# Two mixture-of-experts feed-forward passes around a selective-scan block

A Trainium2 kernel in raw Bass, and a series of changes to it. Each change is traced through the code, then its result is given.

`timetable` simulates engine clocks and returns a list, `steps`, with `scalar_weighs`, `scalar_rounds` and `scalar_splits` beside it; each engine's program walks that list and emits the branches that are its own. Sixteen positions of eight experts with four chunks each give 512 slots, and a slot runs gate product, `silu`, up product, `h` (the in-place product in `HB`) and `down`. Most experts are weighted into a `YE` slot and added to the residual by DMA; "turned" experts are computed transposed, weighted with rows loaded into `YE`, summed in `AT` and transposed back by `t_tr`. Order between engines comes only from semaphore counts such as `v_h`, `m_dn`, `c_acc` and `v_ts`, and `Waits` emits a wait on one when its value exceeds the one already passed.

## The inputs

The reference program's inputs, by name, type and shape:

~~~text
L0_attn_x: float32 [4, 1024, 128]
L0_attn_W_in: float32 [128, 512]
L0_attn_conv_w: float32 [256, 4]
L0_attn_conv_b: float32 [256]
L0_attn_W_x: float32 [256, 96]
L0_attn_W_dt: float32 [64, 256]
L0_attn_b_dt: float32 [256]
L0_attn_A_log: float32 [256, 16]
L0_attn_D_param: float32 [256]
L0_attn_W_out: float32 [256, 128]
L0_ffn_w_router: float32 [128, 8]
L0_ffn_w_gating: float32 [128, 8]
L0_ffn_w_gate: float32 [8, 128, 512]
L0_ffn_w_up: float32 [8, 128, 512]
L0_ffn_w_down: float32 [8, 512, 128]
~~~

## The kernel

This version passes the check below. Parts that the changes do not touch are left out, as marked.

~~~python
from contextlib import ExitStack
import numpy as np
import concourse.bass as bass
from concourse import mybir
ALU = mybir.AluOpType
ACT = mybir.ActivationFunctionType
AX = mybir.AxisListType
F32 = mybir.dt.float32
F32R = mybir.dt.float32r
P = 128
T = 512
NT = 8
SUB = T // P
E = 8
FC = 4
SLOTS = E * FC
NS = 16
RT = 64
LAG = 2
AHEAD = 2
NH = LAG + AHEAD + 2
XR = 5
NA = 3
NG = AHEAD + 1
NB = 4 - NG
HR = 4
YR = 2
BR = 3
WARM = (T, T, T // 2)
EPS_LN = 1e-5
EPS_CW = 1e-9
ORDER = [(0, 0), (0, 1), (0, 2), (0, 3), (1, 0), (0, 4), (1, 1), (0, 5), (1, 2), (0, 6), (0, 7), (1, 3), (1, 4), (1, 5), (1, 6), (1, 7)]
NPOS = len(ORDER)
ENDS = (0, NPOS - 1)
POSITION = {kt: p for p, kt in enumerate(ORDER)}
PREP = 8
LATER = 8
LOADR = 2
LATE = 24
LEAD = 1.4
LAST = 2
FIRST = 2.0
CALM = 1.0
EVERY = 3
SOONER = NS // 2
LATEST = 0.2
SIGNAL = {"pe": .14, "v": .12, "a": .15, "p": .1}
BURST = 2
HURRY = 0
QUICK = [("x2", NT - 1)]
FIRST_BY_VECTOR = (2, 3, 1)
SPARE = 1.0
SUMMED_LATE = 8
SUMMED_LAST = 4.5
TURN_SUMMED = 1.0
LANDED = 5.5
MARGIN = 0.0
SETTLED = 2.0
SUMMED = 10.0
SETS = (32, 33, 34)
STORED = 7.0
LOADED = 8.0
WEIGH = 0.6
TURNS = {0: range(2, 6), 1: range(1, 5), 14: range(3, 8), 15: range(0, 7)}
EASY = 0.4
SPLIT = 2
SPLITS = {0: range(2, 6), 1: range(1, 5), 14: range(3, 8), 15: range(0, 7)}
TURNED = [p * E + e for p in TURNS for e in TURNS[p]]
SPLIT_EXPERTS = [p * E + e for p in SPLITS for e in SPLITS[p]]
TURN_BEGINS = {p * E + TURNS[p][0]: p for p in TURNS}
TURN_ENDS = {p * E + TURNS[p][-1]: p for p in TURNS}
TURN_SUMS = {p * E + TURNS[p][-1]: p for p in TURNS if p == NPOS - 1}
TURNED_SLOTS = {g * FC + c: k * FC + c for k, g in enumerate(SPLIT_EXPERTS) for c in range(FC)}
PAIR = FC // 2
PAIRS = (64,448)
MERGED = [i for i in range(0, NPOS * SLOTS, 2) if PAIRS[0] <= i < PAIRS[1]]
H_DONE = [i + 1 - sum(m < i for m in MERGED) for i in range(NPOS * SLOTS)]
BUFFERED = [g for g in range(NPOS * E) if not (g % E == E - 1 and g // E in ENDS)]
BY_TRANSFER = [g for g in BUFFERED if g not in TURN_BEGINS and g not in TURN_SUMS]
HI_RING = 2
LOW_PAIRS = [i for i in MERGED if i in TURNED_SLOTS]
LOW_DONE = {i: n + 1 - sum(m < i for m in LOW_PAIRS) for i, n in TURNED_SLOTS.items()}
BEGIN_LATER = 3
TURN_LATER = 2
WEIGHED_LATER = {g: BEGIN_LATER if g in TURN_BEGINS else TURN_LATER for g in TURNED if g not in TURN_ENDS}
ROWS = 4.0
def timetable():
# ... lines 88 to 91 left out
    def step(*what, after=0.0, **work):
        steps.append(what)
        for e, c in work.items():
            clock[e] = max(clock[e], after) + c
            after = clock[e] + SIGNAL[e]
        return after
    def give(b, sem, value, at):
        free.append((at, b, (sem, value)))
        free.sort(key=lambda f: f[0])
    def until(at):
        while clock["pe"] < at:
            yield False
    def until_v(at):
        while max(clock["v"], clock["pe"]) < at:
            yield False
    def take():
        while not free or free[0][0] > clock["pe"]:
            yield False
        return free.pop(0)[1:]
# ... lines 111 to 115 left out
    def rows_of_x():
        while xn["lock"] or clock["pe"] < xn["at"]:
            yield False
        xn["lock"] = True
# ... lines 120 to 173 left out
        at = step("p_cw", p, after=at, v=.35)
        if p in TURNS:
            streams["rows"] = weights_rows(p, at)
    def weigh(g):
        if g in TURNED:
            moved = {"p": .9} if g in BY_TRANSFER else {}
            at = step("acc", g, after=clock["pe"] + SIGNAL["pe"], v=.61, **moved)
            weighed_at[g] = at + 5.0
            if g in TURN_SUMS:
                at = step("t_sum", g, after=at, v=.61) + TURN_SUMMED
            elif g in TURN_ENDS:
                at += SUMMED_LATE if g % E < E - 1 else SUMMED_LAST
            if g in TURN_ENDS:
                streams["turn"] = turn_back(TURN_ENDS[g], at)
            return at
        if g % E < E - 1 or g // E not in ENDS:
            if clock["a"] < clock["pe"] + WEIGH:
                scalar_weighs.add(g)
            work = {"a": 1.1} if g in scalar_weighs else {"v": .61}
# ... lines 193 to 196 left out
    def weights_rows(p, at):
        yield from until(at + ROWS)
        bk = yield from take()
        at = step("cw_t", p, bk, after=at, pe=.15, a=.3)
        give(bk[0], "a_ct", list(TURNS).index(p) + 1, at)
        step("cw_store", p)
        rows_at[p] = at + 1.0
    def turn_back(p, at):
        yield from until(at)
        while clock["pe"] + .7 < max(weighed_at.values()):
            yield False
        bk = yield from take()
        at = step("t_tr", p, bk, after=at, pe=.5)
        yield from until_v(max(at, max(weighed_at.values())))
        turned_at[p] = at = step("t_add", p, bk[0], after=at, v=.61)
        give(bk[0], "v_at", list(TURNS).index(p) + 1, at)
# ... lines 213 to 291 left out
    def decays(must=False):
        m = decayed[0]
        if m < NT * NS and m // NS in dt_at and m + BURST <= done[0] + NA and (must or (
                dt_at[m // NS] < clock["pe"] + .5 and clock["a"] < clock["pe"] + CALM)):
            at = step("s_da", m, after=dt_at[m // NS], a=2.56 + 1.24 * BURST)
            for k in range(BURST):
                decay_at[m + k] = at
            decayed[0] = m + BURST
    def calm():
        while clock["a"] > clock["pe"] + CALM:
            yield False
    def bc_loads(upto):
        while loaded[0] < upto and loaded[0] // NS in stored:
            step("bc_load", loaded[0])
            loaded[0] += 1
    def scans(t):
        def enter(n):
            step("s_b", t, n, v=1.17)
# ... lines 310 to 352 left out
    def run(gen):
        for _ in gen:
            clock["pe"] += .2
# ... lines 356 to 369 left out
    def advance(k):
        if k not in streams:
            return None
        w = next(streams[k], "end")
        if w == "end":
            del streams[k]
        return w
# ... lines 377 to 390 left out
    def side(but=None):
        mamba_streams()
        for k in ("rows", "turn", "tail", "prep", "closing"):
            while k != but and advance(k) is True:
                pass
        decays()
        turn[0] += 1
        if HURRY and "scans" not in streams and not begun["scans"]:
            advance("before")
        elif "scans" in streams and (haste or turn[0] % (EVERY if passed[0] < SOONER else 1) == 0):
            advance("before")
        fill(clock["pe"] + LEAD + 1.0)
    def fill(at):
        while clock["v"] + SPARE < at:
            mamba_streams()
            if advance("scans") is not True and advance("before") is not True:
                break
    def finish(k, there=lambda: False):
        while k in streams and not there():
            advance(k)
            if k in streams and not there():
                side(k)
                clock["pe"] += .3
# ... lines 414 to 423 left out
    def gate_of(i):
        at = step("first_g", i, after=sil_at.get(i - NG, 0.0), pe=.69)
        sil_at[i] = step("silu", i, after=at, a=.52)
# ... lines 427 to 443 left out
    def low(i):
        if i in hi_at and i not in lows:
            n = 2 if i in LOW_PAIRS else 1
            lows.update(range(i, i + n))
            step("h_lo", i, n, after=hi_at[i + n - 1], v=.07 + .53 * n)
    def split(i):
        if clock["a"] < clock["pe"] + EASY:
            scalar_splits.add(i)
            at = step("wd_hi", i, a=.31)
        else:
            at = step("wd_hi", i, v=.2)
        return at
    def gates(i):
        if i + AHEAD < total and i + AHEAD != FC:
            gate_of(i + AHEAD)
            side()
    def rounds(i):
        if i in TURNED_SLOTS:
            high(i)
        else:
            low(i - 1)
    def ups(i):
        fill(sil_at[i])
        u_at[i] = step("first", i, after=h_at.get(i - 2, 0.0), pe=.69)
        if i in MERGED:
            side()
            return
        n = 2 if i - 1 in MERGED else 1
        clock["v"] = max(clock["v"], u_at[i], sil_at[i]) + .08 + .53 * n
        steps.append(("h", i + 1 - n, n))
        for k in range(i + 1 - n, i + 1):
            h_at[k] = clock["v"] + SIGNAL["v"]
        for k in range(i + 1 - n, i + 1):
            rounds(k)
        if n == 2:
            for k in range(i + 1 - n, i + 1):
                low(k)
        side()
    def downs(i):
        nonlocal nd
        p, r = divmod(i, SLOTS)
        if i >= LAG:
            step("down", i - LAG, after=h_at[i - LAG], pe=.7 if i - LAG in TURNED_SLOTS else .9)
            nd += 1
            if i + AHEAD == FC:
                gate_of(i + AHEAD)
            if nd // FC - 1 in WEIGHED_LATER and nd % FC == WEIGHED_LATER[nd // FC - 1]:
                if nd % SLOTS // FC == 1:
                    finish("prep")
                weigh(nd // FC - 1)
            m = nd + SPLIT
            if m % PAIR == 0 and m in TURNED_SLOTS:
                split_at[m] = split(m)
                if m not in scalar_splits:
                    step("wd_lo", m, v=.4)
            m -= 1
            if m in scalar_splits:
                step("wd_lo", m, after=split_at[m], v=.35)
            row_loads()
            if nd % SLOTS == 0:
                streams["tail"] = tail(nd // SLOTS - 1)
            elif nd % FC == 0:
                if nd % SLOTS == FC and nd // FC - 1 not in TURNED:
                    finish("prep")
                if nd // FC - 1 not in WEIGHED_LATER:
                    weigh(nd // FC - 1)
        if p == 0:
            e = (r + 1) // 4 + 1
            if r % 4 == 3 and 3 <= e < E:
                step("w_split", e, (0,), a=.6, v=.7)
            e = r // 4 + 1
            if e < E and r % 4 == (0 if e < 3 else 1):
                step("w_split", e, (0, 1) if e < 3 else (1,), a=.6, v=.7)
                if e + 3 < E:
                    step("w_load", e + 3)
            if r == 6:
                step("small_load")
        if i in SETS:
            step("set", SETS.index(i), v=1.4)
        if r >= LOADR and p + 1 < NPOS and ORDER[p + 1][0] == 0:
            t = ORDER[p + 1][1]
            if t >= XR and t not in asked_x and t - XR in stored_out:
                asked_x.add(t)
                loaded_x[t] = max(clock["pe"], stored_out[t - XR] + STORED) + LOADED
                step("x_load", t)
        if p + 1 < NPOS and r >= (PREP if p != 1 else LATER) and p + 1 not in prepared:
            kind, t = ORDER[p + 1]
            if kind == 1 and r == LATE:
                while t not in x2:
                    side()
                    clock["pe"] += .3
            if kind == 0 or t in x2:
                prepared.add(p + 1)
                streams["prep"] = prep(p + 1)
        if r == SLOTS - 3:
            finish("prep", lambda: p + 1 in inputs)
        side()
    for i in range(0, total, 2):
        if i in MERGED:
            gates(i)
            ups(i)
            ups(i + 1)
            gates(i + 1)
            downs(i)
            downs(i + 1)
        else:
            for k in (i, i + 1):
                gates(k)
                ups(k)
                downs(k)
    finish("turn")
    for i in range(nd, total):
        step("down", i, pe=.9)
    run(tail(NPOS - 1))
    return steps, scalar_weighs, scalar_rounds, scalar_splits
class Waits:
    def __init__(self, engine):
        self.engine, self.passed = engine, {}
    def wait_ge(self, sem, value):
        if self.passed.get(id(sem), 0) < value:
            self.passed[id(sem)] = value
            self.engine.wait_ge(sem, value)
def macaron_program(nc, x, W_in, conv_w, conv_b, W_x, W_dt, b_dt, A_log, D_param, W_out,
# ... lines 567 to 570 left out
    with ExitStack() as ctx:
        def sb(name, shape, dt=F32):
            return ctx.enter_context(nc.sbuf_tensor(name, shape, dt))
        WG = sb("WG", [P, 2, E, T], F32R)
        WU = sb("WU", [P, 2, E, T], F32R)
        WD = sb("WD", [P, E, FC, P])
        WI = sb("WI", [P, 2, T], F32R)
        WX = sb("WX", [P, 2, 96])
        WT = sb("WT", [P, 2, 256], F32R)
        WO = sb("WO", [P, 2, P])
        WR = sb("WR", [P, 16])
        CON = sb("CON", [P, P])
        cw_t = sb("cw_t", [P, 2, 4])
        cb_t = sb("cb_t", [P, 2])
        bdt_t = sb("bdt_t", [P, 2])
        d_t = sb("d_t", [P, 2])
        aneg = sb("aneg", [P, 2, NS])
        XT = sb("XT", [P, XR, SUB, P])
        XN = sb("XN", [P, SUB, P])
        WRH = sb("WRH", [P, 2, 32], F32R)
        LR = sb("LR", [P, P])
        LT = sb("LT", [P, SUB, 32])
        XH = sb("XH", [P, 2, 2, T], F32R)
        YE = sb("YE", [P, YR, SUB, P])
        at_hb = nc.sbuf_base
        HB = sb("HB", [P, NH, T])
        HL = nc.alloc_sbuf_tensor_at("HL", [P, NH, T], F32R, offset=at_hb)
        HI = sb("HI", [P, HI_RING, T], F32R)
        WDS = sb("WDS", [P, 2, 2, PAIR, P], F32R)
        AT = sb("AT", [P, T])
        CWD = nc.dram_tensor("CWD", [len(TURNS), SUB * E, P], F32).ap()
        nm = sb("nm", [P, SUB])
        sums = sb("sums", [P, SUB])
# ... lines 604 to 610 left out
        eps = sb("eps", [P, 2])
        lg = sb("lg", [P, SUB, 3, E])
        mx = sb("mx", [P, SUB, 2])
        z4 = sb("z4", [P, SUB, 3, 4])
        z2 = sb("z2", [P, SUB, 3, 2])
        zz = sb("zz", [P, SUB, 3])
        CW = sb("CW", [P, 2, SUB, E])
        sm = sb("sm", [P, SUB])
        BCD = nc.dram_tensor("BCD", [2, 2, NS, T], F32).ap()
        RM = sb("RM", [P, 2, T], F32R)
        DTI = RM[:, 1, :]
        BC = XN[:, :, :].rearrange("p j d -> p (j d)")
        BCB = sb("BCB", [P, BR, 2, T])
        XS = sb("XS", [P, 2, 2, T + 4])
        HT = sb("HT", [P, 2, 3])
        SZ = sb("SZ", [P, 2, 2, T])
        Y = sb("Y", [P, 2, 2, T])
        DX = sb("DX", [P, 2, 2, T + 1])
        DA = sb("DA", [P, NA, 2, T + 1])
        HS = sb("HS", [P, HR, 2, T + 8])
        car = sb("car", [P, 2, NS])
        PS = ctx.enter_context(nc.psum_tensor("PS", [P, 8, T], F32))
        ident = CON[:, 0:P]
        S = {}
        for n in ("c_small c_con c_wr c_acc c_y0 c_y1 c_bcd c_dt o_x init w_hi w_lo dv "
                  "m_ct m_at a_ct a_hh v_hh a_wd v_wh v_hl v_wd v_ts v_at c_ct c_cw0 c_cw1 c_cw2 m_g m_u m_dn m_tr m_lg m_win m_wx m_wt m_wo m_end v_end "
                  "a_ye a_sil a_sum a_mean a_sq a_xn a_car a_lr a_xh a_exp a_neg a_rmh a_win a_tap a_yc a_dbl a_abs a_relu a_sexp a_soft a_yd a_da "
                  "v_h v_mx v_norm v_cw v_ye v_mset v_rm v_halo v_cv v_bc v_db v_sc v_hc v_yz v_x2 v_dt v_dx v_y v_wr v_lt v_xl v_ve v_nm v_xn "
                  "c_x0b m_tr0 v_mv a_sd v_x0 v_xh p_ve s_rs p_nm p_sub p_sm pl").split():
            S[n] = ctx.enter_context(nc.semaphore(n))
        for b in range(BR):
            S[f"c_bc{b}"] = ctx.enter_context(nc.semaphore(f"c_bc{b}"))
        for t in range(NT):
            S[f"c_x{t}"] = ctx.enter_context(nc.semaphore(f"c_x{t}"))
        for e in range(E):
            for k in "gud":
                S[f"c_w{k}{e}"] = ctx.enter_context(nc.semaphore(f"c_w{k}{e}"))
        NSMALL = 13
        def f32(ap):
            return ap.bitcast(F32)
        def bank(b):
            return PS[:, NG + 4 + b, :]
        stI = DA[:, 0, 0, 0:T]
        stT = DA[:, 0, 1, 192:448]
        def stage(e, k):
            return (HS[:, 0, k, 0:T], HS[:, 1, k, 0:T], HS[:, 2, k, 0:T], DX[:, 1, k, 0:T])[e % 4]
        def gate(i):
            return PS[:, i % NG, :]
        def up(i):
            return PS[:, NG + i % 2, :]
        def expert(g):
            return PS[:, NG + 2 + g % 2, :].rearrange("p (j d) -> p j d", j=SUB)
        LAST_EXPERT = NPOS * E - 1
        CUT = SUB - 1
        def part(g, j):
            if g == LAST_EXPERT and j >= CUT:
                return PS[:, (NPOS * SLOTS - 3) % NG, (j - CUT) * P:(j - CUT + 1) * P]
            return expert(g)[:, j, :]
        def first_half(b, h):
            return (bank(b) if h == 0 else up(1))[:, 0:T // 2]
        def turned(g):
            return PS[:, NG + 2 + g % 2, :]
        def buffer(g):
            return YE[:, BUFFERED.index(g) % YR, :, :]
        def flat(ap):
            return ap.rearrange("p j d -> p (j d)")
        def added_ahead(p):
            added_back = steps.index([s for s in steps if s[0] == "t_add" and s[1] == p][0])
            return sum(s[0] == "acc" and s[1] in BY_TRANSFER for s in steps[:added_back])
        def turned_back(p):
            return sum(k <= p for k in TURNS)
        def rows_loads(g):
            same = [k for k in TURNED if k <= g and (BUFFERED.index(k) - BUFFERED.index(g)) % YR == 0]
            return f"c_cw{BUFFERED.index(g) % YR}", 16 * len(same)
        def wait_high(eng, i):
            by_scalar = i in scalar_rounds
            same = [k for k in TURNED_SLOTS if k <= i and (k in scalar_rounds) == by_scalar]
            eng.wait_ge(S["a_hh" if by_scalar else "v_hh"], len(same))
        def wait_weights_high(eng, i):
            by_scalar = i in scalar_splits
            same = [k for k in TURNED_SLOTS if k <= i and k % PAIR == 0 and (k in scalar_splits) == by_scalar]
            eng.wait_ge(S["a_wd" if by_scalar else "v_wh"], len(same))
        def pair(i):
            return TURNED_SLOTS[i] // PAIR
        def wait_high_free(eng, i):
            n = TURNED_SLOTS[i]
            if n >= HI_RING:
                eng.wait_ge(S["m_dn"], [k for k in TURNED_SLOTS if TURNED_SLOTS[k] == n - HI_RING][0] + 1)
        def wait_weights_free(eng, i):
            n = TURNED_SLOTS[i]
            if n >= 2 * PAIR:
                eng.wait_ge(S["m_dn"], [k for k in TURNED_SLOTS if TURNED_SLOTS[k] == n - PAIR - 1][0] + 1)
        def added(g):
            return sum(k < g for k in BY_TRANSFER)
        def wait_weighed(eng, g):
            scalar = sum(k <= g for k in scalar_weighs)
            if g in scalar_weighs:
                eng.wait_ge(S["a_ye"], scalar)
            else:
                eng.wait_ge(S["v_ye"], g + 1 - scalar)
        def wait_position(eng, p):
            if p * E + E - 1 in TURNED:
                eng.wait_ge(S["v_at"], turned_back(p))
            elif p in ENDS:
                wait_weighed(eng, p * E + E - 1)
            else:
                eng.wait_ge(S["c_acc"], 16 * added(p * E + E))
                if p in TURNS:
                    eng.wait_ge(S["v_at"], turned_back(p))
        def wait_buffer(eng, g):
            u = BUFFERED.index(g)
            if u < YR:
                return
            last = BUFFERED[u - YR]
            if last in BY_TRANSFER:
                eng.wait_ge(S["c_acc"], 16 * added(last + 1))
            else:
                wait_weighed(eng, last)
        def carried(m):
            t, n = divmod(m, NS)
            return t // 2 * NS + n + 1
        def wait_count(eng, at):
            if at is not None:
                eng.wait_ge(S[at[0]], at[1])
        def wait_x(eng, what):
            kind, t = what
            if kind == "x":
                eng.wait_ge(S[f"c_x{t}"], 16)
            elif kind == "x1":
                wait_position(eng, POSITION[0, t])
            else:
                eng.wait_ge(S["v_x2"], t + 1)
        block = ctx.enter_context(nc.Block())
        @block.sync
        def _(sy):
            wt = Waits(sy)
            def w_load(e):
                if e >= 4:
                    wt.wait_ge(S["w_lo"], 2 * (e - 4) + 1)
                sy.dma_start(stage(e, 0), w_gate[e]).then_inc(S[f"c_wg{e}"], 16)
                if e >= 4:
                    wt.wait_ge(S["w_lo"], 2 * (e - 4) + 2)
                sy.dma_start(stage(e, 1), w_up[e]).then_inc(S[f"c_wu{e}"], 16)
                sy.dma_start(WD[:, e, :, :], w_down[e].rearrange("(c p) n -> p c n", p=P)).then_inc(S[f"c_wd{e}"], 16)
# ... lines 755 to 825 left out
        def _(pe):
            wt = Waits(pe)
            quick = {}
            def three(o, w, m, low, sem):
                pe.matmul(o, w[0], m[0], start=True, stop=False)
                pe.matmul(o, w[1], m[0], start=False, stop=False)
                wt.wait_ge(S[low[0]], low[1])
                pe.matmul(o, w[0], m[1], start=False, stop=True).then_inc(S[sem], 1)
            def idle_product(n=T):
                pe.matmul(PS[:, NG + 3, 0:n], eps[:, 0:1].broadcast_to([P, P]), eps[:, 0:1].broadcast_to([P, n]), start=True, stop=True)
# ... lines 836 to 842 left out
            for s in steps:
# ... lines 844 to 898 left out
                elif k == "first":
# ... lines 900 to 904 left out
                    if i >= 2:
                        wt.wait_ge(S["v_h"], H_DONE[i - 2])
                    cols = slice(c * P, (c + 1) * P)
                    three(up(i), (WU[:, 0, e, cols], WU[:, 1, e, cols]), (XH[:, p % 2, 0, :], XH[:, p % 2, 1, :]),
                          ("v_xl", p + 1), "m_u")
                elif k == "down":
# ... lines 911 to 916 left out
                    wt.wait_ge(S[f"c_wd{e}"], 16)
                    wt.wait_ge(S["v_h"], H_DONE[i])
                    if g in TURNED and i not in TURNED_SLOTS:
                        pe.matmul(turned(g), WD[:, e, c, :], HB[:, i % NH, :], start=c == 0, stop=c == FC - 1).then_inc(S["m_dn"], 1)
                        continue
                    if g in TURNED:
                        W = WDS[:, pair(i) % 2]
                        first = i // PAIR * PAIR
                        high = HI[:, TURNED_SLOTS[i] % HI_RING, :]
                        wait_weights_high(wt, first)
                        wait_high(wt, i)
                        pe.matmul(turned(g), W[:, 0, c % PAIR, :], high, start=c == 0, stop=False)
                        wt.wait_ge(S["v_wd"], pair(i) + 1)
                        pe.matmul(turned(g), W[:, 1, c % PAIR, :], high, start=False, stop=False)
                        wt.wait_ge(S["v_hl"], LOW_DONE[i])
                        pe.matmul(turned(g), W[:, 0, c % PAIR, :], HL[:, i % NH, :], start=False, stop=c == FC - 1).then_inc(S["m_dn"], 1)
                        continue
                    if g < LAST_EXPERT:
                        for j in range(SUB):
                            z = pe.matmul(part(g, j), HB[:, i % NH, j * P:(j + 1) * P], WD[:, e, c, :],
                                          start=c == 0 and j == 0, stop=c == FC - 1 and j == SUB - 1)
                        z.then_inc(S["m_dn"], 1)
                        continue
                    wt.wait_ge(S["a_sil"], NPOS * SLOTS - 2)
                    for j in range(CUT):
                        z = pe.matmul(part(g, j), HB[:, i % NH, j * P:(j + 1) * P], WD[:, e, c, :],
                                      start=c == 0 and j == 0, stop=c == FC - 1 and j == CUT - 1)
                    if c == FC - 1:
                        z.then_inc(S["m_end"], 1)
                        for k in range(FC):
                            for j in range(CUT, SUB):
                                z = pe.matmul(part(g, j), HB[:, (i - c + k) % NH, j * P:(j + 1) * P], WD[:, e, k, :],
                                              start=k == 0 and j == CUT, stop=k == FC - 1 and j == SUB - 1)
                        z.then_inc(S["m_end"], 1)
                elif k == "cw_t":
                    _, p, (b, at) = s
                    wait_count(wt, at)
                    wt.wait_ge(S["v_cw"], p + 1)
                    pe.transpose(bank(b)[0:SUB * E, 0:P], CW[:, p % 2, :, :].rearrange("p j e -> p (j e)"), ident).then_inc(S["m_ct"], 1)
                elif k == "t_tr":
                    _, p, (b, at) = s
                    wait_count(wt, at)
                    g = p * E + TURNS[p][-1]
                    if g in TURN_SUMS:
                        wt.wait_ge(S["v_ts"], 1)
                    else:
                        wt.wait_ge(S["c_acc"], 16 * added(g + 1))
                    for j in range(SUB):
                        z = pe.transpose(bank(b)[:, j * P:(j + 1) * P], AT[:, j * P:(j + 1) * P], ident)
                    z.then_inc(S["m_at"], 1)
                elif k == "b_in":
                    _, t, j, (b, at) = s
                    wait_count(wt, at)
                    wt.wait_ge(S["a_rmh"], t + 1)
# ... lines 971 to 973 left out
                elif k == "b_x":
# ... lines 975 to 977 left out
                    for j in range(2):
                        z = pe.matmul(bank(b)[0:96, :], WX[:, j, :], Y[:, t % 2, j, :], start=j == 0, stop=j == 1)
                    z.then_inc(S["m_wx"], 1)
                elif k == "b_dt":
                    _, t, j, (b, at) = s
# ... lines 983 to 985 left out
                    pe.matmul(bank(b), WT[:, 0, j * P:(j + 1) * P], DTI, start=True, stop=False)
                    pe.matmul(bank(b), WT[:, 1, j * P:(j + 1) * P], DTI, start=False, stop=True).then_inc(S["m_wt"], 1)
                elif k == "s_out":
                    _, t, (b, at) = s
                    wait_count(wt, at)
                    wt.wait_ge(S["v_yz"], t + 1)
                    for j in range(SUB):
                        for c in range(2):
                            z = pe.matmul(bank(b)[:, j * P:(j + 1) * P], Y[:, t % 2, c, j * P:(j + 1) * P], WO[:, c, :],
                                          start=c == 0, stop=c == 1)
                    z.then_inc(S["m_wo"], 1)
        @block.vector
        def _(v):
            wt = Waits(v)
            quick = 0
            v.memset(eps[:, 0:1], EPS_LN).then_inc(S["init"], 1)
            v.memset(mhalf[:, :], -0.5).then_inc(S["init"], 1)
            v.memset(DA[:, :, :, T], 1.0).then_inc(S["init"], 1)
            v.memset(DX[:, :, :, T], 0.0).then_inc(S["init"], 1)
            dv = 0
            def own(z):
                nonlocal dv
                z.then_inc(S["dv"], 1)
                dv += 1
            for s in steps:
# ... lines 1011 to 1028 left out
                elif k == "ln_first_x":
# ... lines 1030 to 1034 left out
                    v.scalar_tensor_tensor(out=nm[:, :], in0=mv[:, :, 0], scalar=-1.0, in1=rs[:, :], op0=ALU.mult,
                                           op1=ALU.mult).then_inc(S["v_nm"], 1)
                    for j in FIRST_BY_VECTOR:
                        v.tensor_scalar(XN[:, j, :], XT[:, b, j, :], mv[:, j, 0:1], rs[:, j:j + 1], ALU.subtract, ALU.mult
                                        ).then_inc(S["v_x0"], 1)
                elif k == "w_low":
                    wt.wait_ge(S["w_hi"], 1)
                    v.tensor_tensor(WG[:, 1, 0, :], stage(0, 0), f32(WG[:, 0, 0, :]), ALU.subtract).then_inc(S["w_lo"], 1)
                elif k == "p_xh" and s[1] == 0:
                    b = s[3]
# ... lines 1045 to 1066 left out
                elif k == "ln_quick_x":
                    _, q, b = s
                    wt.wait_ge(S["s_rs"], q + 1)
                    wt.wait_ge(S["a_xn"], q)
                    wt.wait_ge(S["m_tr"], q)
                    wt.wait_ge(S["c_bcd"], 16 * NT)
                    quick += 1
                    v.scalar_tensor_tensor(out=nm[:, :], in0=mv[:, :, 0], scalar=-1.0, in1=rs[:, :], op0=ALU.mult,
                                           op1=ALU.mult).then_inc(S["v_nm"], 1)
                    wt.wait_ge(S["v_nm"], quick + 1)
                    for j in range(2, SUB):
# ... lines 1078 to 1090 left out
                elif k == "p_cw":
# ... lines 1092 to 1095 left out
                    v.scalar_tensor_tensor(out=CW[:, p % 2, :, :], in0=lg[:, :, 2, :], scalar=0.5,
                                               in1=sm[:, :].unsqueeze(2).broadcast_to([P, SUB, E]), op0=ALU.mult, op1=ALU.mult).then_inc(S["v_cw"], 1)
                elif k == "acc" and s[1] in TURNED:
                    g = s[1]
                    sem, loads = rows_loads(g)
                    wt.wait_ge(S["m_dn"], FC * (g + 1))
                    wt.wait_ge(S[sem], loads)
                    if g in TURN_BEGINS and g // E > list(TURNS)[0]:
                        wt.wait_ge(S["m_at"], turned_back(g // E) - 1)
                    to = AT[:, :] if g in TURN_BEGINS else flat(buffer(g))
                    v.tensor_tensor(to, turned(g), flat(buffer(g)), ALU.mult).then_inc(S["v_ye"], 1)
                elif k == "t_sum":
                    g = s[1]
                    wait_weighed(wt, g)
                    wt.wait_ge(S["c_acc"], 16 * added(g))
                    v.tensor_tensor(AT[:, :], AT[:, :], flat(buffer(g)), ALU.add).then_inc(S["v_ts"], 1)
                elif k == "t_add":
                    _, p, b = s
                    X = flat(XT[:, ORDER[p][1] % XR, :, :])
                    wt.wait_ge(S["m_at"], turned_back(p))
                    wt.wait_ge(S["c_acc"], 16 * added_ahead(p))
                    v.tensor_tensor(X, X, bank(b), ALU.add).then_inc(S["v_at"], 1)
                elif k == "h_hi" and s[1] not in scalar_rounds:
                    i = s[1]
                    wait_high_free(wt, i)
                    wt.wait_ge(S["v_h"], H_DONE[i])
                    v.tensor_copy(HI[:, TURNED_SLOTS[i] % HI_RING, :], HB[:, i % NH, :]).then_inc(S["v_hh"], 1)
                elif k == "h_lo":
                    _, i, n = s
                    for k in range(i, i + n):
                        wait_high(wt, k)
                    q, r = i % NH, TURNED_SLOTS[i] % HI_RING
                    v.tensor_tensor(HL[:, q:q + n, :], HB[:, q:q + n, :], f32(HI[:, r:r + n, :]), ALU.subtract
                                    ).then_inc(S["v_hl"], 1)
                elif k == "wd_hi" and s[1] not in scalar_splits:
                    i = s[1]
                    c = i % FC
                    wait_weights_free(wt, i)
                    wt.wait_ge(S[f"c_wd{i // FC % E}"], 16)
                    v.tensor_copy(WDS[:, pair(i) % 2, 0], WD[:, i // FC % E, c:c + PAIR, :]).then_inc(S["v_wh"], 1)
                elif k == "wd_lo":
                    i = s[1]
                    c = i % FC
                    wait_weights_high(wt, i)
                    v.tensor_tensor(WDS[:, pair(i) % 2, 1], WD[:, i // FC % E, c:c + PAIR, :], f32(WDS[:, pair(i) % 2, 0]),
                                    ALU.subtract).then_inc(S["v_wd"], 1)
                elif k == "acc" and s[1] not in scalar_weighs:
                    g = s[1]
                    p, e = divmod(g, E)
                    last = g == LAST_EXPERT
                    if not last:
                        wt.wait_ge(S["m_dn"], FC * (g + 1))
                    wt.wait_ge(S["v_cw"], p + 1)
                    if e == E - 1 and p in ENDS:
                        wt.wait_ge(S["c_acc"], 16 * added(g))
                        if p in TURNS:
                            wt.wait_ge(S["v_at"], turned_back(p))
                        for j in range(SUB):
                            if last:
                                wt.wait_ge(S["m_end"], 1 + (j >= CUT))
                            X = XT[:, ORDER[p][1] % XR, j, :]
                            z = v.scalar_tensor_tensor(out=X, in0=part(g, j), scalar=CW[:, p % 2, j, e:e + 1], in1=X,
                                                       op0=ALU.mult, op1=ALU.add)
                            if last:
                                z.then_inc(S["v_end"], 1)
                        if not last:
                            z.then_inc(S["v_ye"], 1)
                    else:
                        wait_buffer(wt, g)
                        v.tensor_tensor(buffer(g), expert(g), CW[:, p % 2, :, e].unsqueeze(2).broadcast_to([P, SUB, P]),
                                        ALU.mult).then_inc(S["v_ye"], 1)
                elif k == "h":
                    _, i, n = s
                    H = HB[:, i % NH:i % NH + n, :]
                    wt.wait_ge(S["a_sil"], i + n)
                    wt.wait_ge(S["m_u"], i + n)
                    v.tensor_tensor(H, PS[:, NG + i % 2:NG + i % 2 + n, :], H, ALU.mult).then_inc(S["v_h"], 1)
                elif k == "w_split":
                    e = s[1]
                    for kk in s[2]:
                        W = (WG, WU)[kk]
                        wt.wait_ge(S["w_hi"], 2 * e + kk + 1)
                        wt.wait_ge(S[f"c_w{'gu'[kk]}{e}"], 16)
                        v.tensor_tensor(W[:, 1, e, :], stage(e, kk), f32(W[:, 0, e, :]), ALU.subtract).then_inc(S["w_lo"], 1)
                elif k == "r_split":
                    wt.wait_ge(S["c_wr"], 32)
# ... lines 1182 to 1184 left out
                    v.tensor_copy(WRH[:, 1, 0:16], f32(WRH[:, 0, 0:16]))
                    v.tensor_tensor(WRH[:, 1, 16:32], f32(WRH[:, 0, 0:16]), f32(WRH[:, 0, 0:16]), ALU.subtract).then_inc(S["v_wr"], 1)
                elif k == "set":
                    kk = s[1]
# ... lines 1189 to 1194 left out
                    else:
                        wt.wait_ge(S["a_neg"], 1)
                        v.tensor_scalar(aneg[:, :, :], aneg[:, :, :], -1.0, None, ALU.mult).then_inc(S["v_mset"], 1)
                elif k == "b_xl":
                    _, t, q, b = s
                    xs = XS[:, t % 2, :, :]
                    wt.wait_ge(S["a_rmh"], t + 1)
                    wt.wait_ge(S["m_tr"], q + 1)
                    v.tensor_tensor(RM[:, 1, :], bank(b), f32(RM[:, 0, :]), ALU.subtract).then_inc(S["v_rm"], 1)
                    if t >= 2:
                        wt.wait_ge(S["a_da"], (t - 1) * NS)
# ... lines 1206 to 1246 left out
                elif k == "s_b":
# ... lines 1248 to 1258 left out
                    v.tensor_tensor(HS[:, m % HR, :, 0:w], rows.unsqueeze(1).broadcast_to([P, 2, w]), DX[:, t % 2, :, 0:w],
                                    ALU.mult).then_inc(S["v_db"], 1)
                elif k == "s_scan":
                    _, t, n, j = s
# ... lines 1263 to 1268 left out
                    H = HS[:, m % HR, j, 0:w]
                    v.tensor_tensor_scan(H, DA[:, m % NA, j, 0:w], H, car[:, j, n:n + 1] if t % 2 else 0.0,
                                         ALU.mult, ALU.add).then_inc(S["v_sc"], 1)
                elif k == "s_hc":
                    _, t, n = s
                    m = t * NS + n
                    H = HS[:, m % HR, :, 0:T]
                    wt.wait_ge(S["v_sc"], 2 * m + 2)
                    wt.wait_ge(S[f"c_bc{m % BR}"], 16 * (m // BR + 1))
                    v.tensor_tensor(H, BCB[:, m % BR, 1, :].unsqueeze(1).broadcast_to([P, 2, T]), H, ALU.mult).then_inc(S["v_hc"], 1)
                elif k == "s_yz":
                    t = s[1]
# ... lines 1281 to 1284 left out
                    if t == NT - 1:
# ... lines 1286 to 1290 left out
                        wt.wait_ge(S["v_y"], LAST)
                    v.tensor_tensor(y, y, SZ[:, t % 2, :, :], ALU.mult).then_inc(S["v_yz"], 1)
                elif k == "s_add":
                    _, t, b = s
                    X = XT[:, t % XR, :, :].rearrange("p j d -> p (j d)")
                    wt.wait_ge(S["m_wo"], t + 1)
                    v.tensor_tensor(X, X, bank(b), ALU.add).then_inc(S["v_x2"], 1)
        @block.scalar
        def _(a):
            wt = Waits(a)
            quick = 0
            for s in steps:
                k = s[0]
                if k == "w_split":
                    e = s[1]
                    for kk in s[2]:
                        W = (WG, WU)[kk]
                        wt.wait_ge(S[f"c_w{'gu'[kk]}{e}"], 16)
                        a.activation(W[:, 0, e, :], stage(e, kk), ACT.Copy).then_inc(S["w_hi"], 1)
                elif k == "w_high":
                    wt.wait_ge(S["c_wg0"], 16)
                    a.activation(WG[:, 0, 0, :], stage(0, 0), ACT.Copy).then_inc(S["w_hi"], 1)
                elif k == "ln_first":
                    wt.wait_ge(S["init"], 1)
                    a.activation(eps[:, 1:2], eps[:, 0:1], ACT.Sqrt)
                    wt.wait_ge(S["v_mv"], 1)
                    a.activation(ve[:, :], mv[:, :, 1], ACT.Sqrt, bias=eps[:, 0:1]).then_inc(S["a_sd"], 1)
                elif k == "ln_first_x":
                    b = s[1]
                    wt.wait_ge(S["v_nm"], 1)
                    a.activation(XN[:, 0, :], XT[:, b, 0, :], ACT.Identity, bias=nm[:, 0:1], scale=rs[:, 0:1]).then_inc(S["a_xn"], 1)
                elif k == "p_xh" and s[1] == 0:
                    b = s[3]
                    wt.wait_ge(S["m_tr"], 1)
                    a.activation(XH[:, 0, 0, 0:T // 2], first_half(b, 0), ACT.Copy).then_inc(S["a_xh"], 1)
                elif k == "ln_quick_x":
# ... lines 1327 to 1353 left out
                elif k == "p_xh":
                    _, p, q, b = s
                    wt.wait_ge(S["m_tr"], q + 1)
                    if p >= 2:
                        wt.wait_ge(S["m_u"], (p - 1) * SLOTS)
                        wt.wait_ge(S["m_lg"], p - 1)
                    a.activation(XH[:, p % 2, 0, :], bank(b), ACT.Copy).then_inc(S["a_xh"], 1)
                elif k == "p_logits":
                    _, p, (b, at) = s
                    wt.wait_ge(S["m_lg"], p + 1)
                    if p:
                        wt.wait_ge(S["v_lt"], p)
                    if p - 1 in TURNS:
                        wt.wait_ge(S["c_ct"], 16 * turned_back(p - 1))
                    rows = bank(b)[0:32, :].rearrange("p (j q c) -> p q j c", j=SUB, q=SUB)
                    for q in range(SUB):
# ... lines 1370 to 1489 left out
            def own(z):
                nonlocal pl
                z.then_inc(S["pl"], 1)
                pl += 1
            def after_own():
                wt.wait_ge(S["pl"], pl)
# ... lines 1496 to 1567 left out
_INS = ['L0_attn_x', 'L0_attn_W_in', 'L0_attn_conv_w', 'L0_attn_conv_b', 'L0_attn_W_x', 'L0_attn_W_dt', 'L0_attn_b_dt',
        'L0_attn_A_log', 'L0_attn_D_param', 'L0_attn_W_out', 'L0_ffn_w_router', 'L0_ffn_w_gating', 'L0_ffn_w_gate',
        'L0_ffn_w_up', 'L0_ffn_w_down']
def _constants():
    return np.eye(P, dtype=np.float32)
def kernel(**inputs):
# ... lines 1574 to 1577 left out
    for name in _INS:
        a = np.ascontiguousarray(inputs[name])
        arrays[f"in_{name}_dram"] = a
        args.append(nc.dram_tensor(f"in_{name}_dram", a.shape, mybir.dt.from_np(a.dtype), kind="ExternalInput").ap())
    c = _constants()
    arrays["in_const_dram"] = c
    args.append(nc.dram_tensor("in_const_dram", c.shape, F32, kind="ExternalInput").ap())
    args.append(nc.dram_tensor("out_0_dram", (4, 1024, P), F32, kind="ExternalOutput").ap())
# ... lines 1586 to 1589 left out
~~~

## The check

Each version is built for the chip and then run in the instruction-level simulator with its race detector on. The run must end, and the outputs must be finite and agree with the reference within bounds. A version can fail by a data race (a PSUM bank conflict among them), a semaphore race, a deadlock, NaN or inf, wrong values, a read of memory that it has not written, or a refusal by the build. The simulator fills memory that was never written with NaN and refuses most reads of bytes that still belong to an earlier tile.

## Change 1, to the kernel above

~~~diff
--- before.py
+++ after.py
@@ -53,6 +53,7 @@
 SUMMED_LATE = 8
 SUMMED_LAST = 4.5
 TURN_SUMMED = 1.0
+LANDS = 0.5
 LANDED = 5.5
 MARGIN = 0.0
 SETTLED = 2.0
@@ -61,18 +62,19 @@
 STORED = 7.0
 LOADED = 8.0
 WEIGH = 0.6
-TURNS = {0: range(2, 6), 1: range(1, 5), 14: range(3, 8), 15: range(0, 7)}
-EASY = 0.4
+TURNS = {0: range(2, 6), 1: range(1, 5), 14: range(4, 8), 15: range(0, 7)}
+EASY = 0.8
 SPLIT = 2
-SPLITS = {0: range(2, 6), 1: range(1, 5), 14: range(3, 8), 15: range(0, 7)}
+SPLITS = {0: range(2, 6), 1: range(1, 5), 14: range(4, 8), 15: range(0, 7)}
 TURNED = [p * E + e for p in TURNS for e in TURNS[p]]
 SPLIT_EXPERTS = [p * E + e for p in SPLITS for e in SPLITS[p]]
 TURN_BEGINS = {p * E + TURNS[p][0]: p for p in TURNS}
 TURN_ENDS = {p * E + TURNS[p][-1]: p for p in TURNS}
-TURN_SUMS = {p * E + TURNS[p][-1]: p for p in TURNS if p == NPOS - 1}
+SUMMING = (NPOS - 2, NPOS - 1)
+TURN_SUMS = {p * E + TURNS[p][-1]: p for p in TURNS if p in SUMMING}
 TURNED_SLOTS = {g * FC + c: k * FC + c for k, g in enumerate(SPLIT_EXPERTS) for c in range(FC)}
 PAIR = FC // 2
-PAIRS = (64,448)
+PAIRS = (64,416)
 MERGED = [i for i in range(0, NPOS * SLOTS, 2) if PAIRS[0] <= i < PAIRS[1]]
 H_DONE = [i + 1 - sum(m < i for m in MERGED) for i in range(NPOS * SLOTS)]
 BUFFERED = [g for g in range(NPOS * E) if not (g % E == E - 1 and g // E in ENDS)]
@@ -180,7 +182,7 @@
             at = step("acc", g, after=clock["pe"] + SIGNAL["pe"], v=.61, **moved)
             weighed_at[g] = at + 5.0
             if g in TURN_SUMS:
-                at = step("t_sum", g, after=at, v=.61) + TURN_SUMMED
+                at = step("t_sum", g, after=max(at, weighed_at[g - 1] - LANDS), v=.61) + TURN_SUMMED
             elif g in TURN_ENDS:
                 at += SUMMED_LATE if g % E < E - 1 else SUMMED_LAST
             if g in TURN_ENDS:
@@ -724,6 +726,8 @@
             last = BUFFERED[u - YR]
             if last in BY_TRANSFER:
                 eng.wait_ge(S["c_acc"], 16 * added(last + 1))
+            elif last in TURN_SUMS:
+                eng.wait_ge(S["v_ts"], sum(k <= last for k in TURN_SUMS))
             else:
                 wait_weighed(eng, last)
         def carried(m):
@@ -958,7 +962,7 @@
                     wait_count(wt, at)
                     g = p * E + TURNS[p][-1]
                     if g in TURN_SUMS:
-                        wt.wait_ge(S["v_ts"], 1)
+                        wt.wait_ge(S["v_ts"], sum(k <= g for k in TURN_SUMS))
                     else:
                         wt.wait_ge(S["c_acc"], 16 * added(g + 1))
                     for j in range(SUB):
~~~

The change starts position 14's turned experts one later, gives that position its own `t_sum`, makes `v_ts` a running count in `wait_buffer` and `t_tr`, ends `PAIRS` at 416 and adjusts modelled times. Two things are to be checked: whether `wait_buffer` keeps a `YE` slot unwritten until `t_sum` has read it, and whether each `t_tr` reads `AT` only after its position's last addition.

`BUFFERED` leaves out experts 7 and 127, so expert 119 has index 118 and slot 118 % 2 = 0 of `YE`. Its `acc` writes that slot, and `t_sum` reads it in `v.tensor_tensor(AT[:, :], AT[:, :], flat(buffer(g)), ALU.add)`, which increments `v_ts`. The slot's next user is expert 121, index 120: `wait_buffer` finds `last` = 119 in `TURN_SUMS` and waits for `v_ts` at 1, the increment attached to that read. Expert 126 has the last index, 125, and no successor. The slot stays unwritten until it has been read.

Position 14 turns experts 116 to 119. `acc` of 116 writes `AT`, 117 and 118 are in `BY_TRANSFER`, and 119 is added by `t_sum` after `wt.wait_ge(S["c_acc"], 16 * added(g))`, which counts both transfers. Its `t_tr` waits for `v_ts` at 1, position 15's at 2, and the vector engine runs the two sums in that order. Expert 120 overwrites `AT` only at `m_at` 3, position 14's transpose. Each `t_tr` therefore reads its own finished sum.

Verdict: it passes the check.

Result: the version passed the check.

## Change 2, on top of change 1

~~~diff
--- before.py
+++ after.py
@@ -1002,6 +1002,7 @@
         def _(v):
             wt = Waits(v)
             quick = 0
+            v.memset(HB[:, 0, :], 0.0).then_inc(S["init"], 1)
             v.memset(eps[:, 0:1], EPS_LN).then_inc(S["init"], 1)
             v.memset(mhalf[:, :], -0.5).then_inc(S["init"], 1)
             v.memset(DA[:, :, :, T], 1.0).then_inc(S["init"], 1)
@@ -1122,14 +1123,12 @@
                 elif k == "h_hi" and s[1] not in scalar_rounds:
                     i = s[1]
                     wait_high_free(wt, i)
-                    wt.wait_ge(S["v_h"], H_DONE[i])
+                    wt.wait_ge(S["v_h"], i + 1)
                     v.tensor_copy(HI[:, TURNED_SLOTS[i] % HI_RING, :], HB[:, i % NH, :]).then_inc(S["v_hh"], 1)
                 elif k == "h_lo":
-                    _, i, n = s
-                    for k in range(i, i + n):
-                        wait_high(wt, k)
-                    q, r = i % NH, TURNED_SLOTS[i] % HI_RING
-                    v.tensor_tensor(HL[:, q:q + n, :], HB[:, q:q + n, :], f32(HI[:, r:r + n, :]), ALU.subtract
+                    i = s[1]
+                    wait_high(wt, i)
+                    v.tensor_tensor(HL[:, i % NH, :], HB[:, i % NH, :], f32(HI[:, TURNED_SLOTS[i] % HI_RING, :]), ALU.subtract
                                     ).then_inc(S["v_hl"], 1)
                 elif k == "wd_hi" and s[1] not in scalar_splits:
                     i = s[1]
@@ -1168,12 +1167,12 @@
                         wait_buffer(wt, g)
                         v.tensor_tensor(buffer(g), expert(g), CW[:, p % 2, :, e].unsqueeze(2).broadcast_to([P, SUB, P]),
                                         ALU.mult).then_inc(S["v_ye"], 1)
-                elif k == "h":
-                    _, i, n = s
-                    H = HB[:, i % NH:i % NH + n, :]
-                    wt.wait_ge(S["a_sil"], i + n)
-                    wt.wait_ge(S["m_u"], i + n)
-                    v.tensor_tensor(H, PS[:, NG + i % 2:NG + i % 2 + n, :], H, ALU.mult).then_inc(S["v_h"], 1)
+                elif k == "first":
+                    i = s[1]
+                    H = HB[:, i % NH, :]
+                    wt.wait_ge(S["a_sil"], i + 1)
+                    wt.wait_ge(S["m_u"], i + 1)
+                    v.tensor_tensor(H, up(i), H, ALU.mult).then_inc(S["v_h"], 1)
                 elif k == "w_split":
                     e = s[1]
                     for kk in s[2]:
@@ -1315,7 +1314,7 @@
                     wt.wait_ge(S["c_wg0"], 16)
                     a.activation(WG[:, 0, 0, :], stage(0, 0), ACT.Copy).then_inc(S["w_hi"], 1)
                 elif k == "ln_first":
-                    wt.wait_ge(S["init"], 1)
+                    wt.wait_ge(S["init"], 2)
                     a.activation(eps[:, 1:2], eps[:, 0:1], ACT.Sqrt)
                     wt.wait_ge(S["v_mv"], 1)
                     a.activation(ve[:, :], mv[:, :, 1], ACT.Sqrt, bias=eps[:, 0:1]).then_inc(S["a_sd"], 1)
~~~

The change makes the vector engine multiply `HB` one slot at a time at `first` instead of at `h`, makes `h_lo` single-slot, and adds a leading `HB` memset that increments `init`. Two things are to be checked: whether each wait on `init` still covers the memset its reader needs, and whether each `H_DONE` wait on `v_h` covers the product of the slot being read.

`init` counts the vector engine's opening memsets in order. In the version it starts from, `v.memset(eps[:, 0:1], EPS_LN)` is the first; now `v.memset(HB[:, 0, :], 0.0)` precedes it, and `eps` is written only at count 2. The diff raises one wait, `ln_first` on the scalar engine. On PE, `idle_product` takes `eps[:, 0:1]` for both operands, holds no wait of its own, and the PE program is untouched. The wait in front of it stands in lines left out; if it asks for the first increment, as `ln_first` did, that count stood for the `eps` memset and now stands for the `HB` memset. The product may then read `eps` while its memset is still to come: a data race.

`H_DONE` is also unchanged and subtracts one per merged pair: with 64 in `MERGED`, `H_DONE[65]` is 66 - 1 = 65. The new `first` branch increments `v_h` once per slot, so slot 65's product is increment 66. `down` of slot 65 passes at 65 and reads `HB[:, 5, :]` unordered with that product. This second fault begins in position 2; the race on `eps` belongs to the opening memsets and is met first.

Verdict: it fails with a data race.

Result: the version failed with a data race.

~~~text
RaceCondition: Single-core race (core 0)
READ(eps) without proper synchronization with prior op WRITE(eps) which is DVE instruction #2, but this READ is only synchronized with DVE instructions through #1.
Prior Instruction I-7297 : DVE Memset out=[dt.float32@eps_set:[[2, 128], [1, 1]]] mode=Const constant=925353388  update:S[init]++1
Current Instruction I-466 :  PE Matmult wait:S[init]>=1 out=[dt.float32@PS_set+3072:[[4096, 128], [1, 512]]] in=[dt.float32@eps_set:[[2, 128], [0, 512]], dt.float32@eps_set:[[2, 128], [0, 128]]] start_tensor_calc=True stop_tensor_calc=True tile_size=(128, 128) tile_position=(0, 0) 
~~~

## Change 3, on top of change 1

~~~diff
--- before.py
+++ after.py
@@ -726,10 +726,8 @@
             last = BUFFERED[u - YR]
             if last in BY_TRANSFER:
                 eng.wait_ge(S["c_acc"], 16 * added(last + 1))
-            elif last in TURN_SUMS:
+            else:
                 eng.wait_ge(S["v_ts"], sum(k <= last for k in TURN_SUMS))
-            else:
-                wait_weighed(eng, last)
         def carried(m):
             t, n = divmod(m, NS)
             return t // 2 * NS + n + 1
~~~

The change makes `wait_buffer` wait on `v_ts` for every previous user of a slot outside `BY_TRANSFER`, removing its call to `wait_weighed`. Two things are to be checked: whether a `YE` slot last used by an expert in `TURN_BEGINS` is rewritten only after that expert's `acc` has read it, and whether a slot last used by one in `TURN_SUMS` is rewritten only after its `t_sum`.

Experts 2 and 4 of position 0 are both turned, with indices 2 and 4 in `BUFFERED`, so both use slot 0 of `YE`. Their weight rows arrive by DMA: `rows_loads` gives `c_cw0` at 16 for expert 2 and at 32 for expert 4, and expert 2's `acc` reads the slot after the first count. For expert 4, `wait_buffer` finds `last` = 2, which is in `TURN_BEGINS` and so not in `BY_TRANSFER`. It now waits for `v_ts` at `sum(k <= last for k in TURN_SUMS)`. `TURN_SUMS` holds 119 and 126, so the value is 0, and `Waits.wait_ge` emits nothing because 0 < 0 is false.

The removed `wait_weighed` waited for expert 2's `v_ye`, and through it for the first load. Now the second load may write slot 0 while the first is still landing and before `acc` has read it. The Trainium skill's page on DMA says that sharing a queue does not order two transfers' writes.

Expert 119's slot passes to expert 121, which waits for `v_ts` at 1, expert 119's `t_sum`; 126 has no successor. That place holds, but slot 0 is already raced over in position 0.

Verdict: it fails with a data race.

Result: the version failed with a data race.

~~~text
RaceCondition: Single-core race (core 0)
WRITE(YE) without proper synchronization with prior op WRITE(YE) that updates c_cw0 to 16, but this WRITE only waited on c_cw0 >= 0. Both are SDMA packets (numbered per (queue, engine) ring, over the whole run, in the order their producers registered them): prior is packets on HWDGE queue of SP (qSPDynamicHW) engines 0,1,2,3,4,5,6,7,8,9,10,11,12,13,14,15 (#41 on engine 0); current is packets on HWDGE queue of SP (qSPDynamicHW) engines 0,1,2,3,4,5,6,7,8,9,10,11,12,13,14,15 (#49 on engine 0): same ring (engine 0), but no packet from #41 up to (not including) #49 carries DMB or WB, and a bit on t [cut]
[cut]
~~~
